# A change to a kernel

A Trainium2 kernel in Tile. Each change is traced through the code before it is run; then its result is given, and at the end why.

## The inputs

The reference program's inputs, by name, type and shape:

~~~text
x: float32 [128, 64, 512]
itok_B_1_198: int32 [128]
L0_cond_weights: float32 [200, 64, 64]
L0_ffn_W1: float32 [2048, 512]
L0_ffn_b1: float32 [2048]
L0_ffn_W2: float32 [512, 2048]
L0_ffn_b2: float32 [512]
~~~

## The kernel

This version passes the check below.

~~~python
from contextlib import ExitStack
import concourse.bass as bass
import concourse.tile as tile
from concourse import bass_isa, mybir
from concourse._compat import with_exitstack
from concourse.masks import make_identity
F32 = mybir.dt.float32
BF16 = mybir.dt.bfloat16
F32R = mybir.dt.float32r
F8 = mybir.dt.float8e4
I8 = mybir.dt.int8
I32 = mybir.dt.int32
AF = mybir.ActivationFunctionType
ALU = mybir.AluOpType
AX = mybir.AxisListType
PSUM = bass.MemoryType.PSUM
P = 128
THRESHOLD = 0.05
QMAX = 7.0
EPS = 1e-8
class InOrder:
    def __init__(self, tc, engine):
        self._tc, self._engine = tc, engine
    def __getattr__(self, name):
        make = getattr(self._engine, name)
        return lambda *args, **kw: self._tc.keep_in_program_order(make(*args, **kw))
@with_exitstack
def tile_cond_ternary_ffn(
    ctx: ExitStack,
    tc: tile.TileContext,
    x: bass.AP,
    conditions: bass.AP,
    weights: bass.AP,
    W1: bass.AP,
    b1: bass.AP,
    W2: bass.AP,
    b2: bass.AP,
    out: bass.AP,
):
    nc = tc.nc
    pe, act, dve, pool, sp = (
        InOrder(tc, e) for e in (nc.tensor, nc.scalar, nc.vector, nc.gpsimd, nc.sync)
    )
    B, C, T = x.shape
    S, _, D = weights.shape
    H = W1.shape[0]
    assert 2 * C == P and 2 * D == P and W1.shape[1] == T and C == D
    NT = T // P
    NH = H // P
    PAIRS = 4
    BLK = PAIRS * P
    NB = B // (2 * PAIRS)
    NG = 4
    GH = NH // NG
    WCH = GH * T
    LAG = 2
    const = ctx.enter_context(tc.tile_pool(name="const", bufs=1))
    big = ctx.enter_context(tc.tile_pool(name="big", bufs=22))
    gather = ctx.enter_context(tc.tile_pool(name="gather", bufs=PAIRS))
    half = ctx.enter_context(tc.tile_pool(name="half", bufs=6))
    ps_c = ctx.enter_context(tc.tile_pool(name="ps_c", bufs=2, space=PSUM))
    ps_h = ctx.enter_context(tc.tile_pool(name="ps_h", bufs=2, space=PSUM))
    ps_y = ctx.enter_context(tc.tile_pool(name="ps_y", bufs=1, space=PSUM))
    x_blk = x.rearrange("(n j p) c t -> n (p c) j t", j=PAIRS, p=2)
    out_blk = out.rearrange("(n j p) c t -> n (p c) j t", j=PAIRS, p=2)
    def pair_of_pairs(h):
        return slice(h * PAIRS // 2, (h + 1) * PAIRS // 2)
    def load_x(n):
        xt = big.tile([P, PAIRS, T], F32, tag="big", name=f"xt_{n}")
        for h in range(2):
            js = pair_of_pairs(h)
            sp.dma_start(out=xt[:, js, :], in_=x_blk[n][:, js, :])
        return xt
    first = big.tile([P, 5, max(B, P)], F32, tag="big", name="first")
    cond_i = first[:, 0, :B].bitcast(I32)
    sp.dma_start(out=cond_i, in_=conditions.partition_broadcast(P))
    nat1, nat2 = [], []
    for g in range(NG):
        w = big.tile([P, GH, T], F32, tag="big", name=f"nat1_{g}")
        rows1 = W1[g * GH * P : (g + 1) * GH * P, :].rearrange("(k p) t -> p k t", p=P)
        for ks in [slice(0, GH)] if g < NG - 1 else [slice(0, GH // 2), slice(GH // 2, GH)]:
            sp.dma_start(out=w[:, ks, :], in_=rows1[:, ks, :])
        nat1.append(w)
    x_next = load_x(0)
    b1n = first[:NH, 4, :P]
    sp.dma_start(out=b1n, in_=b1.rearrange("(k p) -> k p", p=P))
    for g in range(NG):
        w = big.tile([P, NT, GH * P], F32, tag="big", name=f"nat2_{g}")
        sp.dma_start(
            out=w,
            in_=W2[:, g * GH * P : (g + 1) * GH * P].rearrange("(i p) h -> p i h", p=P),
        )
        nat2.append(w)
    b2b = const.tile([P, T], F32)
    sp.dma_start(out=b2b, in_=b2.partition_broadcast(P))
    ident_b = const.tile([P, P], BF16)
    make_identity(nc, ident_b)
    ident_f = const.tile([P, P], F32)
    make_identity(nc, ident_f)
    ones_b = const.tile([P, P], BF16)
    pool.memset(ones_b, 1.0)
    ones_f = const.tile([P, P], F32)
    pool.memset(ones_f, 1.0)
    chan = const.tile([P, 1], I32)
    for h in range(2):
        pool.iota(chan[h * C : (h + 1) * C, :], pattern=[[0, 1]], base=0, channel_multiplier=1)
    chan_f = const.tile([P, 1], F32)
    dve.tensor_copy(chan_f, chan)
    rows = const.tile([P, B // 2], I32)
    cond_f = first[:, 1, :B]
    dve.tensor_copy(cond_f, cond_i)
    wrap = first[:, 2, :B]
    dve.tensor_scalar(wrap, cond_f, 0.0, float(S), ALU.is_lt, ALU.mult)
    dve.tensor_tensor(cond_f, cond_f, wrap, ALU.add)
    dve.tensor_scalar(cond_f, cond_f, 0.0, float(S - 1), ALU.max, ALU.min)
    cond_2 = cond_f.rearrange("p (j two) -> p j two", two=2)
    def half_of(h):
        return slice(h * C, (h + 1) * C)
    for h in range(2):
        dve.tensor_scalar(
            rows[half_of(h), :],
            cond_2[half_of(h), :, h],
            float(C),
            chan_f[half_of(h), :],
            ALU.mult,
            ALU.add,
        )
    table = weights.rearrange("s c d -> (s c) d")
    diag = const.tile([P, PAIRS, P], F32)
    pool.memset(diag, 0.0)
    def fetch(n, j):
        pair = n * PAIRS + j
        wg = gather.tile([P, D], F32, tag="wg", name=f"wg_{pair}")
        pool.indirect_dma_start(
            out=wg[:, :],
            out_offset=None,
            in_=table,
            in_offset=bass.IndirectOffsetOnAxis(ap=rows[:, pair : pair + 1], axis=0),
        )
        return wg
    def place(j, wg):
        for h in range(2):
            pool.tensor_copy(diag[half_of(h), j, h * D : (h + 1) * D], wg[half_of(h), :])
    def parts(n):
        return [big.tile([P, NT, BLK], F32R, tag="big", name=f"x{k}_{n}") for k in range(2)]
    def split(src, hi, lo, engine=dve):
        act.copy(hi, src)
        engine.tensor_tensor(lo, src, hi, ALU.subtract)
    def mix(xt, j, pc):
        for c in range(NT):
            pe.matmul(
                out=pc[:, c, :],
                lhsT=xt[:, j, c * P : (c + 1) * P],
                rhs=diag[:, j, :],
                start=True,
                stop=True,
            )
    def condition(n, j, xt, two):
        pc = ps_c.tile([P, NT, P], F32, tag="pc", name=f"pc_{n}_{j}")
        mix(xt, j, pc)
        split(pc, *(t[:, :, j * P : (j + 1) * P] for t in two))
    w1t = big.tile([P, NH, NT, P], F8, tag="big", name="w1t")
    w1t_f = w1t.rearrange("p h c k -> p h (c k)")
    w2t = big.tile([P, NH, T], F8, tag="big", name="w2t")
    def spread(top1, out, wide_top):
        dve.tensor_copy(wide_top, top1.to_broadcast([P, P]))
        tops = ps_c.tile([P, P], F32, tag="pc", name=f"tops_{out.name}")
        pe.transpose(tops, wide_top, ident_f)
        return tops
    def thresholds(w, top, room):
        top1 = const.tile([P, 1], F32, name=f"top1_{w}")
        dve.tensor_reduce(top1, top, AX.X, ALU.max)
        delta = const.tile([P, 1], F32, name=f"delta_{w}")
        tops = spread(top1, delta, room)
        yield
        dve.tensor_reduce(delta, tops, AX.X, ALU.max)
        dve.tensor_scalar(delta, delta, THRESHOLD, None, ALU.mult)
        minus = const.tile([P, 1], F32, name=f"minus_{w}")
        dve.tensor_scalar(minus, delta, -1.0, None, ALU.mult)
        yield delta, minus
    def alpha_of(w, sums, count):
        dve.tensor_scalar(count, count, 1.0, None, ALU.max)
        dve.reciprocal(count, count)
        alpha = const.tile([P, 1], F32, name=f"alpha_{w}")
        dve.tensor_tensor(alpha, sums, count, ALU.mult)
        return alpha
    def turn(dst, src, name):
        pt = ps_c.tile([P, len(src), NT, P], BF16, tag="pc", name=f"pt_{name}")
        for i, tiles in enumerate(src):
            for c, t in enumerate(tiles):
                pe.transpose(pt[:, i, c, :], t, ident_b)
        return lambda engine, dst=dst, i=slice(0, len(src)): (
            engine.copy(dst, pt[:, i], saturate=False)
            if engine is act
            else engine.tensor_copy(dst, pt[:, i], saturate=False)
        )
    def turn1(g, i, sign):
        hc = g * GH + 2 * i
        return turn(
            w1t[:, hc : hc + 2],
            [
                [sign[:, (2 * i + k) * T + c * P :][:, :P] for c in range(NT)]
                for k in range(2)
            ],
            f"1_{g}_{i}",
        )
    def turn2(g, i, sign):
        hc = g * GH + 2 * i
        return turn(
            w2t[:, hc : hc + 2].rearrange("p k (c d) -> p k c d", c=NT),
            [
                [sign[:, c * GH * P + (2 * i + k) * P :][:, :P] for c in range(NT)]
                for k in range(2)
            ],
            f"2_{g}_{i}",
        )
    def flat(w):
        return w.rearrange("p a b -> p (a b)")
    signs = [big.tile([P, 2, WCH], BF16, tag="big", name=f"signs_{i}") for i in range(2)]
    junk = big.tile([P, 2, WCH], BF16, tag="big", name="junk")
    above, above_last = junk[:, 0, :], junk[:, 1, :]
    top_1 = const.tile([P, NG + 1], F32)
    sums1 = const.tile([P, NG], F32)
    def sign1(g):
        act.activation(signs[g // 2][:, g % 2, :], flat(nat1[g]), AF.Sign)
    def abs1(g):
        if g == NG - 1:
            mags.append(big.tile([P, GH, T], F32, tag="big", name="mag"))
        else:
            mags.append(nat1[g])
        act.activation(flat(mags[g]), flat(nat1[g]), AF.Abs)
    mags = []
    idle = ps_h.tile([P, T], F32, tag="ph", name="idle")
    pool.memset(above[:, :T], 1.0)
    for _ in range(64):
        pe.matmul(out=idle, lhsT=ones_b, rhs=above[:, :T], start=True, stop=True)
    def largest1(i, w):
        dve.tensor_reduce(
            top_1[:, i : i + 1], flat(w), AX.X, ALU.max, apply_absolute_value=True
        )
    for g in range(NG - 1):
        largest1(g, nat1[g])
        sign1(g)
        abs1(g)
    for h in range(2):
        largest1(NG - 1 + h, nat1[NG - 1][:, h * GH // 2 : (h + 1) * GH // 2, :])
    fetched = [fetch(0, j) for j in range(PAIRS)]
    for j in range(PAIRS):
        place(j, fetched[j])
    fetched = [fetch(1, j) for j in range(PAIRS)]
    two_next = parts(0)
    pcs = []
    def mix0(j):
        pc = ps_y.tile([P, NT, P], F32, tag=f"py{j}", name=f"pc_0_{j}")
        mix(x_next, j, pc)
        pcs.append(pc)
    def hi0(j):
        act.copy(two_next[0][:, :, j * P : (j + 1) * P], pcs[j])
    def lo0(j):
        part = slice(j * P, (j + 1) * P)
        dve.tensor_tensor(
            two_next[1][:, :, part], pcs[j], two_next[0][:, :, part], ALU.subtract
        )
    find = thresholds("w1", top_1, first[:, 3, :P])
    next(find)
    delta1, minus1 = next(find)
    mix0(0)
    mix0(1)
    hi0(0)
    hi0(1)
    tern1 = {}
    def mask1(g):
        both = big.tile([P, 2, WCH], BF16, tag="big", name=f"tern1_{g}")
        dve.tensor_scalar(both[:, 0, :], flat(mags[g]), delta1, None, ALU.is_gt)
        tern1[g] = both
    def signed1(g):
        both = tern1[g]
        dve.tensor_tensor(
            both[:, 1, :], both[:, 0, :], signs[g // 2][:, g % 2, :], ALU.mult
        )
        return both[:, 1, :]
    def count1(g, number, first, final):
        for i in range(WCH // T):
            pe.matmul(
                out=number,
                lhsT=ones_b,
                rhs=tern1[g][:, 0, i * T : (i + 1) * T],
                start=(first and i == 0),
                stop=(final and i == WCH // T - 1),
            )
    def above1(g):
        act.activation(
            above, flat(mags[g]), AF.Relu, bias=minus1, accum_out=sums1[:, g : g + 1]
        )
    mask1(0)
    signed1(0)
    lo0(0)
    lo0(1)
    mix0(2)
    turned = turn1(0, 0, tern1[0][:, 1, :])
    mix0(3)
    pb = ps_c.tile([P, NH], F32, tag="pc", name="pb")
    pe.transpose(pb, b1n, ident_f[:NH, :NH])
    b1t = const.tile([P, NH], F32)
    w1f0 = big.tile([P, 4, NT, P], F32R, tag="big", name="w1f0")
    turned(act, w1f0[:, 0], 0)
    hi0(2)
    hi0(3)
    turned(act)
    sign1(3)
    lo0(2)
    lo0(3)
    dve.tensor_copy(b1t, pb)
    cond = {0: two_next}
    hidden = {}
    wide1 = {(0, 0): w1f0[:, 0]}
    wide2 = {}
    ypsum = {}
    ys = []
    ymax = const.tile([P, NB + 1, PAIRS], F32)
    alpha = {}
    def widen1(n, hc):
        w = w1f0[:, hc % 4] if n == 0 else w1f[:, hc % 2]
        pool.tensor_copy(w, w1t[:, hc])
        wide1[n, hc] = w
    def widen2(n, hc):
        if n == 0 and hc < NH - LAG:
            w = w2f0[0][:, hc % 4]
        elif n == NB - 1 and hc == NH - 1:
            w = w1f[:, 0].rearrange("p c h -> p (c h)")
        else:
            w = w2f[:, hc % 2]
        pool.tensor_copy(w, w2t[:, hc])
        wide2[n, hc] = w
    def layer1(n, hc, ph, pieces=1):
        w = wide1.pop((n, hc))
        for i in range(pieces):
            part = slice(i * BLK // pieces, (i + 1) * BLK // pieces)
            for c in range(NT):
                for k in range(2):
                    pe.matmul(
                        out=ph[:, part],
                        lhsT=w[:, c, :],
                        rhs=cond[n][k][:, c, part],
                        start=(c == 0 and k == 0),
                        stop=(c == NT - 1 and k == 1),
                    )
    def bend(n, hc, ph, two, hf, engine=dve):
        act.activation(hf, ph, AF.Gelu, bias=b1t[:, hc : hc + 1], scale=alpha[1])
        split(hf, *two, engine)
        hidden[n, hc] = two
    def layer2(n, hc, js=range(PAIRS)):
        two = hidden[n, hc]
        w = wide2[n, hc]
        if hc == 0:
            ypsum[n] = [
                ps_y.tile([P, T], F32, tag=f"py{j}", name=f"py{j}_{n}") for j in range(PAIRS)
            ]
        for j in js:
            for k in range(2):
                pe.matmul(
                    out=ypsum[n][j],
                    lhsT=two[k][:, j * P : (j + 1) * P],
                    rhs=w,
                    start=(hc == 0 and k == 0),
                    stop=(hc == NH - 1 and k == 1),
                )
    def result(n, j):
        if j == 0:
            ys.append(big.tile([P, PAIRS, T], F32, tag="big", name=f"y{n}"))
        dve.scalar_tensor_tensor(
            ys[n][:, j, :], ypsum[n][j], alpha[2], b2b, ALU.mult, ALU.add
        )
    def largest(n, j):
        dve.tensor_reduce(
            ymax[:, n, j : j + 1], ys[n][:, j, :], AX.X, ALU.max, apply_absolute_value=True
        )
    waiting = {}
    pairs0 = {}
    ring = big.tile([P, 4, BLK], F32, tag="big", name="ring")
    def early(hc):
        slot = (hc + 1) % 5
        if slot < 2:
            ph = ps_h.tile([P, BLK], F32, tag="ph", name=f"ph_0_{hc}")
        else:
            ph = ps_y.tile([P, BLK], F32, tag=f"py{slot - 2}", name=f"ph_0_{hc}")
        layer1(0, hc, ph, 2 if hc == 0 else 1)
        waiting[hc] = ph
    def early_bend(hc):
        if hc % 2 == 0:
            pairs0[hc // 2] = big.tile([P, 2, 2, BLK], F32R, tag="big", name=f"h_{hc}")
        h = pairs0[hc // 2]
        bend(
            0,
            hc,
            waiting.pop(hc),
            [h[:, hc % 2, k, :] for k in range(2)],
            ring[:, hc % 4, :],
            pool if hc % 2 == 0 and hc < 10 else dve,
        )
    def alpha_1():
        total = ps_c.tile([P, NG], F32, tag="pc", name="total1")
        pe.matmul(out=total, lhsT=ones_f, rhs=sums1, start=True, stop=True)
        count = const.tile([P, 1], F32, name="count1")
        dve.tensor_reduce(count, number, AX.X, ALU.add)
        count_last = const.tile([P, 1], F32, name="count1_last")
        dve.tensor_reduce(count_last, number_last, AX.X, ALU.add)
        kept = const.tile([P, 1], F32, name="kept1")
        dve.tensor_reduce(kept, total, AX.X, ALU.add)
        dve.scalar_tensor_tensor(kept, count, delta1, kept, ALU.mult, ALU.add)
        dve.tensor_tensor(count, count, count_last, ALU.add)
        alpha[1] = alpha_of("w1", kept, count)
    top_2 = const.tile([P, NG], F32)
    delta = []
    signs2 = {}
    sums2 = const.tile([P, 2, NG], F32)
    def largest2(g):
        dve.tensor_reduce(
            top_2[:, g : g + 1], flat(nat2[g]), AX.X, ALU.max, apply_absolute_value=True
        )
    def signed2(g):
        delta2, minus2 = delta
        both = big.tile([P, 2, WCH], BF16, tag="big", name=f"tern2_{g}")
        signs2[g] = both
        dve.tensor_scalar(both[:, 0, :], flat(nat2[g]), minus2, None, ALU.is_lt)
        yield
        dve.scalar_tensor_tensor(
            both[:, 1, :], flat(nat2[g]), delta2, both[:, 0, :], ALU.is_gt, ALU.subtract
        )
        yield
    def sum2(g):
        both = signs2[g]
        act.activation(
            both[:, 0, :], both[:, 1, :], AF.Square, accum_out=sums2[:, 1, g : g + 1]
        )
        dve.tensor_tensor_reduce(
            out=flat(nat2[g]),
            in0=flat(nat2[g]),
            in1=both[:, 1, :],
            scale=1.0,
            scalar=0.0,
            op0=ALU.mult,
            op1=ALU.add,
            accum_out=sums2[:, 0, g : g + 1],
        )
    def alpha_2():
        total = ps_c.tile([P, 2, NG], F32, tag="pc", name="total2")
        pe.matmul(
            out=total.rearrange("p a g -> p (a g)"),
            lhsT=ones_f,
            rhs=sums2.rearrange("p a g -> p (a g)"),
            start=True,
            stop=True,
        )
        both = const.tile([P, 2], F32, name="both2")
        dve.tensor_reduce(both, total, AX.X, ALU.add)
        alpha[2] = alpha_of("w2", both[:, 0:1], both[:, 1:2])
    widen1(0, 1)
    early(0)
    mask1(1)
    turned = turn1(0, 1, tern1[0][:, 1, :])
    turned(act)
    widen1(0, 2)
    number = ps_y.tile([P, T], F32, tag="py3", name="number")
    count1(0, number, True, False)
    signed1(1)
    abs1(3)
    mask1(2)
    above1(0)
    above1(1)
    early(1)
    turned = turn1(1, 0, tern1[1][:, 1, :])
    count1(1, number, False, False)
    widen1(0, 3)
    mask1(3)
    turned(act)
    above1(2)
    early(2)
    widen1(0, 4)
    dve.tensor_tensor_reduce(
        out=above_last,
        in0=flat(mags[3]),
        in1=tern1[3][:, 0, :],
        scale=1.0,
        scalar=0.0,
        op0=ALU.mult,
        op1=ALU.add,
        accum_out=sums1[:, 3:4],
    )
    turned = turn1(1, 1, tern1[1][:, 1, :])
    count1(2, number, False, True)
    number_last = ps_c.tile([P, T], F32, tag="pc", name="number_last")
    count1(3, number_last, True, True)
    early(3)
    turned(dve)
    widen1(0, 5)
    for j in range(PAIRS):
        place(j, fetched[j])
    alpha_1()
    signed1(2)
    early(4)
    largest2(0)
    early_bend(0)
    x_next = load_x(1)
    two_next = parts(1)
    find = thresholds("w2", top_2, above.bitcast(F32)[:, :P])
    made = {}
    w2f0 = []
    puts = {}
    def put(key):
        puts.pop(key)(act)
    def ahead(hc):
        if hc in (6, 7):
            puts[hc] = turn1(2, hc - 6, tern1[2][:, 1, :])
        if hc in (10, 11):
            puts[hc] = turn1(3, hc - 10, tern1[3][:, 1, :])
        if hc == 14:
            puts["2a"] = turn2(0, 0, signs2[0][:, 1, :])
        if hc == 15:
            puts["2b"] = turn2(0, 1, signs2[0][:, 1, :])
    def behind(hc):
        if hc in (6, 8, 10, 11):
            put({8: 7}.get(hc, hc))
        if hc in (5, 6, 8):
            largest2({5: 1, 6: 2, 8: 3}[hc])
        if hc == 7:
            signed1(3)
        if hc == 10:
            next(find)
            delta.extend(next(find))
            made[0] = signed2(0)
            next(made[0])
        if hc == 11:
            next(made[0])
        if hc == 14:
            put("2a")
        if hc == 15:
            w2f0.append(big.tile([P, 4, T], F32R, tag="big", name="w2f0"))
            widen2(0, 0)
    for hc in range(5, NH):
        ahead(hc)
        early(hc)
        if hc + 1 < NH:
            widen1(0, hc + 1)
        early_bend(hc - 4)
        behind(hc)
    widen2(0, 1)
    early_bend(NH - 4)
    early_bend(NH - 3)
    put("2b")
    made[1] = signed2(1)
    next(made[1])
    early_bend(NH - 2)
    next(made[1])
    early_bend(NH - 1)
    for hc in range(NH - LAG):
        if hc + 2 < NH - LAG:
            widen2(0, hc + 2)
        layer2(0, hc)
        g, i = divmod(hc, GH)
        if g + 1 < NG and i in (1, 2):
            turn2(g + 1, i - 1, signs2[g + 1][:, 1, :])(act)
        if g + 2 < NG:
            if i == 0:
                made[g + 2] = signed2(g + 2)
            if i in (0, 2):
                next(made[g + 2])
        if hc in (1, 3, 5, 7):
            condition(1, hc // 2, x_next, two_next)
        if 8 <= hc < 8 + NG:
            sum2(hc - 8)
    cond[1] = two_next
    w1f = half.tile([P, 2, NT, P], F32R, tag="half", name="w1f")
    w2f = half.tile([P, 2, T], F32R, tag="half", name="w2f")
    hf = half.tile([P, 2, BLK], F32, tag="half", name="hf")
    widen1(1, 0)
    widen2(0, NH - LAG)
    steps = [(n, hc) for n in range(NB) for hc in range(NH)]
    again = []
    dying = [flat(t).bitcast(F32).rearrange("p (j t) -> p j t", j=PAIRS) for t in (w1t_f, w2t)]
    def lend(t, n, hc):
        if n == NB - 1 and hc % (NH // PAIRS) == NH // PAIRS - 1:
            j = hc // (NH // PAIRS)
            sp.dma_start(out=dying[t][:, j, :], in_=x_blk[3 + t][:, j, :])
    for s in range(NH, len(steps)):
        n, hc = steps[s]
        if s + 1 < len(steps):
            widen1(*steps[s + 1])
            lend(0, *steps[s + 1])
        widen2(*steps[s + 1 - LAG])
        lend(1, *steps[s + 1 - LAG])
        if n + 1 < NB:
            if hc == 0:
                x_next = load_x(n + 1)
                two_next = parts(n + 1)
                fetched = []
            if 2 <= hc < 2 + PAIRS:
                fetched.append(fetch(n + 1, hc - 2))
            if 7 <= hc < 7 + PAIRS:
                place(hc - 7, fetched[hc - 7])
        if n == NB - 1 and hc < 3:
            again.append(load_x(hc))
        ph = ps_h.tile([P, BLK], F32, tag="ph", name=f"ph_{n}_{hc}")
        layer1(n, hc, ph)
        two = half.tile([P, 2, BLK], F32R, tag="half", name=f"h_{n}_{hc}")
        bend(n, hc, ph, [two[:, k, :] for k in range(2)], hf[:, hc % 2, :])
        if n + 1 < NB and 8 <= hc < 8 + PAIRS:
            condition(n + 1, hc - 8, x_next, two_next)
            cond[n + 1] = two_next
        if hc == LAG:
            for j in range(PAIRS):
                largest(n - 1, j)
        if s == len(steps) - 1:
            break
        if s == NH + 1:
            alpha_2()
        layer2(*steps[s - LAG])
        if steps[s - LAG][1] == NH - 1:
            for j in range(PAIRS):
                result(n - 1, j)
    n = NB - 1
    widen2(n, NH - 1)
    lend(1, n, NH - 1)
    again += [t for t in dying]
    for _ in range(2):
        again.append(load_x(len(again)))
    dve.tensor_reduce(
        ymax[:, NB, 0:1], ymax[:, : NB - 1].rearrange("p n j -> p (n j)"), AX.X, ALU.max
    )
    for j in range(PAIRS):
        for hc in range(NH - 1 - LAG, NH):
            layer2(n, hc, [j])
        y = ypsum[n][j]
        dve.scalar_tensor_tensor(y, y, alpha[2], b2b, ALU.mult, ALU.add)
        dve.tensor_reduce(
            ymax[:, n, j : j + 1], y, AX.X, ALU.max, apply_absolute_value=True
        )
    ymax1 = const.tile([P, 1], F32)
    dve.tensor_reduce(
        ymax1, ymax.rearrange("p n j -> p (n j)")[:, n * PAIRS : NB * PAIRS + 1], AX.X, ALU.max
    )
    scale = const.tile([P, 1], F32, name="scale")
    tops = spread(ymax1, scale, diag[:, 0, :])
    dve.tensor_reduce(scale, tops, AX.X, ALU.max)
    dve.tensor_scalar(scale, scale, 1.0 / QMAX, EPS, ALU.mult, ALU.add)
    inverse = const.tile([P, 1], F32)
    dve.reciprocal(inverse, scale)
    halves = []
    for i in range(6):
        m, h = len(again) + i // 2, i % 2
        xt = half.tile([P, PAIRS // 2, T], F32, tag="half", name=f"xt_{m}_{h}")
        sp.dma_start(out=xt, in_=x_blk[m][:, pair_of_pairs(h), :])
        halves.append(xt)
    xs = [[xt[:, pair_of_pairs(h), :] for h in range(2)] for xt in again]
    xs += [halves[i : i + 2] for i in (0, 2, 4)]
    quant = flat(diag).bitcast(I8).rearrange("p (k t) -> p k t", k=PAIRS)
    AHEAD = len(xs)
    for n in range(NB):
        while len(xs) < min(AHEAD + 3 * n // 2, NB):
            xt = load_x(len(xs))
            xs.append([xt[:, pair_of_pairs(h), :] for h in range(2)])
        for h in range(2):
            q = quant[:, h * PAIRS // 2 : (h + 1) * PAIRS // 2, :]
            if n < NB - 1:
                y = res = ys[n][:, pair_of_pairs(h), :]
                act.activation(flat(q), flat(y), AF.Identity, scale=inverse)
                dve.scalar_tensor_tensor(
                    flat(y), flat(q), scale, flat(xs[n][h]), ALU.mult, ALU.add
                )
            else:
                res = xs[n][h]
                for k in range(PAIRS // 2):
                    y = ypsum[n][h * PAIRS // 2 + k]
                    act.activation(q[:, k, :], y, AF.Identity, scale=inverse)
                    dve.scalar_tensor_tensor(
                        res[:, k, :], q[:, k, :], scale, res[:, k, :], ALU.mult, ALU.add
                    )
            pool.dma_start(out=out_blk[n][:, pair_of_pairs(h), :], in_=res)
_INS = [
    "x",
    "itok_B_1_198",
    "L0_cond_weights",
    "L0_ffn_W1",
    "L0_ffn_b1",
    "L0_ffn_W2",
    "L0_ffn_b2",
]
def kernel(**inputs):
    import numpy as np
    import concourse.bacc as bacc
    from concourse.bass_utils import run_bass_kernel_spmd
    nc = bacc.Bacc("TRN2", target_bir_lowering=False, num_devices=1)
    arrays, args = {}, []
    for name in _INS:
        a = np.ascontiguousarray(inputs[name])
        arrays[f"in_{name}"] = a
        args.append(
            nc.dram_tensor(
                f"in_{name}", a.shape, mybir.dt.from_np(a.dtype), kind="ExternalInput"
            ).ap()
        )
    shape = inputs["x"].shape
    args.append(nc.dram_tensor("out_0", shape, F32, kind="ExternalOutput").ap())
    with tile.TileContext(nc) as tc:
        tile_cond_ternary_ffn(tc, *args)
    r = run_bass_kernel_spmd(nc, [arrays], core_ids=[0])
    return r.results[0]["out_0"]
~~~

## The check

Each version is built for the chip and then run in the instruction-level simulator with its race detector on. The run must end, and the outputs must be finite and agree with the reference within bounds. A version can fail by a data race, a semaphore race, a deadlock, NaN or inf, wrong values, a read of memory that it has not written, or a refusal by the build. The simulator fills memory that was never written with NaN and refuses most reads of bytes that still belong to an earlier tile. Tile gives a tile its slot at its first write; tiles of one tag take their slots in the order in which the code first writes them, while other ready work may be reordered; a deadlock over slots is found when the kernel is built. The race detector takes semaphore waits and drains, with what follows from them, as order. Queue order serves between TensorE's matmuls and transposes, except in the row-tile case below; on another engine it does not order a compute instruction's write after an earlier compute instruction's read, whatever the distance. It also counts as data races, when nothing orders them, two engines on one PSUM bank and 32-partition quadrant, reads included; two matmuls from different row tiles of one tiling mode into one bank and quadrant; and two Pool instructions in which different Q7 cores both read or both write the same 16 partitions, the cores being counted from each operand's start partition. A wait on an engine's compute instruction covers its earlier compute instructions. Most reads of SBUF or PSUM bytes last written under another tensor's name are refused, padding included.

## Change 1, to the kernel above

~~~diff
--- before.py
+++ after.py
@@ -54,10 +54,12 @@
     GH = NH // NG
     WCH = GH * T
     LAG = 2
+    SEVEN = range(2, 12)
+    HALF = BLK // 2
     const = ctx.enter_context(tc.tile_pool(name="const", bufs=1))
-    big = ctx.enter_context(tc.tile_pool(name="big", bufs=22))
+    big = ctx.enter_context(tc.tile_pool(name="big", bufs=20))
     gather = ctx.enter_context(tc.tile_pool(name="gather", bufs=PAIRS))
-    half = ctx.enter_context(tc.tile_pool(name="half", bufs=6))
+    half = ctx.enter_context(tc.tile_pool(name="half", bufs=10))
     ps_c = ctx.enter_context(tc.tile_pool(name="ps_c", bufs=2, space=PSUM))
     ps_h = ctx.enter_context(tc.tile_pool(name="ps_h", bufs=2, space=PSUM))
     ps_y = ctx.enter_context(tc.tile_pool(name="ps_y", bufs=1, space=PSUM))
@@ -70,7 +72,13 @@
         for h in range(2):
             js = pair_of_pairs(h)
             sp.dma_start(out=xt[:, js, :], in_=x_blk[n][:, js, :])
+        return [xt[:, pair_of_pairs(h), :] for h in range(2)]
+    def half_x(n, h):
+        xt = half.tile([P, PAIRS // 2, T], F32, tag="half", name=f"xt_{n}_{h}")
+        sp.dma_start(out=xt, in_=x_blk[n][:, pair_of_pairs(h), :])
         return xt
+    def split_x(n):
+        return [half_x(n, h) for h in range(2)]
     first = big.tile([P, 5, max(B, P)], F32, tag="big", name="first")
     cond_i = first[:, 0, :B].bitcast(I32)
     sp.dma_start(out=cond_i, in_=conditions.partition_broadcast(P))
@@ -150,7 +158,7 @@
         for c in range(NT):
             pe.matmul(
                 out=pc[:, c, :],
-                lhsT=xt[:, j, c * P : (c + 1) * P],
+                lhsT=xt[j // 2][:, j % 2, c * P : (c + 1) * P],
                 rhs=diag[:, j, :],
                 start=True,
                 stop=True,
@@ -302,8 +310,9 @@
     pb = ps_c.tile([P, NH], F32, tag="pc", name="pb")
     pe.transpose(pb, b1n, ident_f[:NH, :NH])
     b1t = const.tile([P, NH], F32)
-    w1f0 = big.tile([P, 4, NT, P], F32R, tag="big", name="w1f0")
-    turned(act, w1f0[:, 0], 0)
+    wf1 = [half.tile([P, 2, NT, P], F32R, tag="half", name=f"wf1_{i}") for i in range(2)]
+    w1f = [wf1[i // 2][:, i % 2] for i in range(4)]
+    turned(act, w1f[0], 0)
     hi0(2)
     hi0(3)
     turned(act)
@@ -313,23 +322,23 @@
     dve.tensor_copy(b1t, pb)
     cond = {0: two_next}
     hidden = {}
-    wide1 = {(0, 0): w1f0[:, 0]}
+    wide1 = {(0, 0): w1f[0]}
     wide2 = {}
     ypsum = {}
     ys = []
     ymax = const.tile([P, NB + 1, PAIRS], F32)
     alpha = {}
     def widen1(n, hc):
-        w = w1f0[:, hc % 4] if n == 0 else w1f[:, hc % 2]
+        w = w1f[hc % 4] if n == 0 else w1f[hc % 2]
         pool.tensor_copy(w, w1t[:, hc])
         wide1[n, hc] = w
     def widen2(n, hc):
         if n == 0 and hc < NH - LAG:
-            w = w2f0[0][:, hc % 4]
+            w = w2f[hc % 4]
         elif n == NB - 1 and hc == NH - 1:
-            w = w1f[:, 0].rearrange("p c h -> p (c h)")
+            w = flat(w1f[0])
         else:
-            w = w2f[:, hc % 2]
+            w = w2f[hc % 2]
         pool.tensor_copy(w, w2t[:, hc])
         wide2[n, hc] = w
     def layer1(n, hc, ph, pieces=1):
@@ -347,8 +356,15 @@
                     )
     def bend(n, hc, ph, two, hf, engine=dve):
         act.activation(hf, ph, AF.Gelu, bias=b1t[:, hc : hc + 1], scale=alpha[1])
-        split(hf, *two, engine)
+        if engine is None:
+            act.copy(two[0], hf)
+            open_low[n, hc] = lambda: dve.tensor_tensor(two[1], hf, two[0], ALU.subtract)
+        else:
+            split(hf, *two, engine)
         hidden[n, hc] = two
+    open_low = {}
+    def low(n, hc):
+        open_low.pop((n, hc), lambda: None)()
     def layer2(n, hc, js=range(PAIRS)):
         two = hidden[n, hc]
         w = wide2[n, hc]
@@ -377,7 +393,8 @@
         )
     waiting = {}
     pairs0 = {}
-    ring = big.tile([P, 4, BLK], F32, tag="big", name="ring")
+    rings = [half.tile([P, 2, BLK], F32, tag="half", name=f"ring_{i}") for i in range(2)]
+    ring = [rings[i // 2][:, i % 2, :] for i in range(4)]
     def early(hc):
         slot = (hc + 1) % 5
         if slot < 2:
@@ -395,7 +412,7 @@
             hc,
             waiting.pop(hc),
             [h[:, hc % 2, k, :] for k in range(2)],
-            ring[:, hc % 4, :],
+            ring[hc % 4],
             pool if hc % 2 == 0 and hc < 10 else dve,
         )
     def alpha_1():
@@ -503,9 +520,10 @@
     early_bend(0)
     x_next = load_x(1)
     two_next = parts(1)
+    wf2 = [half.tile([P, 2, T], F32R, tag="half", name=f"wf2_{i}") for i in range(2)]
+    w2f = [wf2[i // 2][:, i % 2, :] for i in range(4)]
     find = thresholds("w2", top_2, above.bitcast(F32)[:, :P])
     made = {}
-    w2f0 = []
     puts = {}
     def put(key):
         puts.pop(key)(act)
@@ -535,7 +553,6 @@
         if hc == 14:
             put("2a")
         if hc == 15:
-            w2f0.append(big.tile([P, 4, T], F32R, tag="big", name="w2f0"))
             widen2(0, 0)
     for hc in range(5, NH):
         ahead(hc)
@@ -570,11 +587,124 @@
         if 8 <= hc < 8 + NG:
             sum2(hc - 8)
     cond[1] = two_next
-    w1f = half.tile([P, 2, NT, P], F32R, tag="half", name="w1f")
-    w2f = half.tile([P, 2, T], F32R, tag="half", name="w2f")
-    hf = half.tile([P, 2, BLK], F32, tag="half", name="hf")
+    x_next, two_next, fetched = [], [], []
+    hf = ring
     widen1(1, 0)
     widen2(0, NH - LAG)
+    w1p = w1t_f.rearrange("p (k two) m -> p k two m", two=2)
+    a11, a12 = w1p[:, :, 0, : 2 * P], w1p[:, :, 0, 2 * P :]
+    a21, a22 = w1p[:, :, 1, : 2 * P], w1p[:, :, 1, 2 * P :]
+    extra = {}
+    def combine():
+        w1s = big.tile([P, NH // 2, 4, 2 * P], F8, tag="big", name="w1s")
+        extra["w1s"] = w1s
+        s1, s2, s4, s3 = (w1s[:, :, i, :] for i in range(4))
+        for out, in0, in1, op in (
+            (s1, a21, a22, ALU.add),
+            (s2, s1, a11, ALU.subtract),
+            (s4, a12, s2, ALU.subtract),
+            (s3, a11, a21, ALU.subtract),
+        ):
+            dve.tensor_tensor(out, in0, in1, op, saturate=False)
+            yield
+    def groups(k):
+        w1s = extra["w1s"]
+        return (
+            ((0, 0, T, w1t_f[:, 2 * k]),),
+            ((1, 0, T // 2, w1s[:, k, 0]), (1, T // 2, T, w1t_f[:, 2 * k + 1, T // 2 :])),
+            ((2, 0, T, flat(w1s[:, k, 1:3])),),
+            ((3, 0, T // 2, w1s[:, k, 3]),),
+        )
+    def widen7(k, g):
+        for i, lo, hi, src in groups(k)[g]:
+            pool.tensor_copy(flat(w1f[i])[:, lo:hi], src)
+    def parts7(n):
+        return (
+            big.tile([P, 2, NT, HALF], F32R, tag="big", name=f"xb_{n}"),
+            [big.tile([P, 4, 2, HALF], F32R, tag="big", name=f"xt{k}_{n}") for k in range(2)],
+            half.tile([P, 2, 2, HALF], F32R, tag="half", name=f"xl_{n}"),
+        )
+    def condition7(n, j, xt, two):
+        xb, xts, xl = two
+        cols = slice(j * C, (j + 1) * C)
+        pc = ps_c.tile([P, NT, P], F32, tag="pc", name=f"pc_{n}_{j}")
+        mix(xt, j, pc)
+        act.copy(xb[:, 0, :, cols], pc[:, :, :C])
+        act.copy(xl[:, 0, :, cols], pc[:, 2:, C:])
+        t, b12 = extra["t"], extra["b12"]
+        act.copy(b12, pc[:, :2, C:])
+        dve.tensor_tensor(t[:, 0], b12, pc[:, :2, :C], ALU.subtract)
+        dve.tensor_tensor(t[:, 2], pc[:, 2:, C:], b12, ALU.subtract)
+        dve.tensor_tensor(t[:, 1], pc[:, 2:, C:], t[:, 0], ALU.subtract)
+        dve.tensor_tensor(t[:, 3], pc[:, 2:, :C], t[:, 1], ALU.subtract)
+        dve.tensor_tensor(xb[:, 1, :, cols], pc[:, :, :C], xb[:, 0, :, cols], ALU.subtract)
+        dve.tensor_tensor(xl[:, 1, :, cols], pc[:, 2:, C:], xl[:, 0, :, cols], ALU.subtract)
+        t8 = t.rearrange("p a c d -> p (a c) d")
+        hi, lo = (x.rearrange("p a c d -> p (a c) d")[:, :, cols] for x in xts)
+        act.copy(hi, t8)
+        dve.tensor_tensor(lo, t8, hi, ALU.subtract)
+    def product(out, w, b, first):
+        for c in range(2):
+            for k in range(2):
+                pe.matmul(
+                    out=out,
+                    lhsT=w[:, c, :],
+                    rhs=b[k][:, c, :],
+                    start=(first and c == 0 and k == 0),
+                    stop=(c == 1 and k == 1),
+                    skip_group_check=True,
+                )
+    def seven(n, k, behind, second):
+        xb, xts, xl = cond[n]
+        b11, b21 = [xb[:, i, :2] for i in range(2)], [xb[:, i, 2:] for i in range(2)]
+        b22 = [xl[:, i] for i in range(2)]
+        t1, t2, t3, t4 = ([x[:, q] for x in xts] for q in range(4))
+        x, y = extra["xy"] if k % 2 == 0 else extra["xy"][::-1]
+        x, y = x[:, :HALF], y[:, :HALF]
+        z = extra["z"]
+        p4, p5 = z[:, :HALF], z[:, HALF:]
+        def tokens(t):
+            return t.rearrange("p (j h d) -> p h j d", j=PAIRS, h=2)
+        def turned(t):
+            return t.rearrange("p (j d) -> p j d", j=PAIRS)
+        chunks = []
+        for i in range(2):
+            two = half.tile([P, 2, BLK], F32R, tag="half", name=f"h_{n}_{2 * k + i}")
+            chunks.append([two[:, q, :] for q in range(2)])
+        ha, hb = hf[0], hf[1]
+        ha_2, hb_2 = tokens(ha), tokens(hb)
+        behind(0)
+        product(x, w1f[0][:, :2], b11, True)
+        act.copy(ha_2[:, 0], turned(x))
+        product(y, w1f[0][:, 2:], b21, True)
+        behind(1)
+        dve.tensor_tensor(ha_2[:, 0], turned(y), ha_2[:, 0], ALU.add)
+        product(p5, w1f[1][:, :2], t1, True)
+        product(p4, w1f[1][:, 2:], t4, False)
+        behind(2)
+        act.copy(hb_2, z.rearrange("p (h j d) -> p h j d", h=2, j=PAIRS))
+        second(0)
+        product(x, w1f[2][:, :2], t2, False)
+        act.copy(ha_2[:, 1], turned(x))
+        second(1)
+        second(2)
+        product(p5, w1f[2][:, 2:], b22, False)
+        dve.tensor_tensor(ha_2[:, 1], turned(p5), ha_2[:, 1], ALU.add)
+        bend(n, 2 * k, ha, chunks[0], ha, None)
+        behind(3)
+        second(3)
+        second(4)
+        product(x, w1f[3][:, :2], t3, False)
+        dve.tensor_tensor(
+            hb_2, turned(x).unsqueeze(1).to_broadcast([P, 2, PAIRS, C]), hb_2, ALU.add
+        )
+        low(n, 2 * k)
+        behind(4)
+        for i in range(5, 8):
+            second(i)
+        def later():
+            bend(n, 2 * k + 1, hb, chunks[1], hb, None)
+        return later
     steps = [(n, hc) for n in range(NB) for hc in range(NH)]
     again = []
     dying = [flat(t).bitcast(F32).rearrange("p (j t) -> p j t", j=PAIRS) for t in (w1t_f, w2t)]
@@ -582,46 +712,125 @@
         if n == NB - 1 and hc % (NH // PAIRS) == NH // PAIRS - 1:
             j = hc // (NH // PAIRS)
             sp.dma_start(out=dying[t][:, j, :], in_=x_blk[3 + t][:, j, :])
-    for s in range(NH, len(steps)):
+    def eight(s):
         n, hc = steps[s]
         if s + 1 < len(steps):
-            widen1(*steps[s + 1])
-            lend(0, *steps[s + 1])
+            ahead = steps[s + 1]
+            if ahead[0] not in SEVEN:
+                widen1(*ahead)
+                lend(0, *ahead)
+            else:
+                for g in (2, 3, 0):
+                    widen7(0, g)
         widen2(*steps[s + 1 - LAG])
         lend(1, *steps[s + 1 - LAG])
         if n + 1 < NB:
             if hc == 0:
-                x_next = load_x(n + 1)
-                two_next = parts(n + 1)
-                fetched = []
+                x_next.append(load_x(n + 1) if n + 1 < NB - 1 else split_x(n + 1))
+                two_next.append(parts7(n + 1) if n + 1 in SEVEN else parts(n + 1))
             if 2 <= hc < 2 + PAIRS:
                 fetched.append(fetch(n + 1, hc - 2))
             if 7 <= hc < 7 + PAIRS:
-                place(hc - 7, fetched[hc - 7])
-        if n == NB - 1 and hc < 3:
-            again.append(load_x(hc))
+                place(hc - 7, fetched[hc - 7 - PAIRS])
+        if n == NB - 1 and hc == 0:
+            again.append(load_x(0))
+        if n == NB - 1 and hc in (1, 2):
+            again.append(split_x(hc))
         ph = ps_h.tile([P, BLK], F32, tag="ph", name=f"ph_{n}_{hc}")
         layer1(n, hc, ph)
         two = half.tile([P, 2, BLK], F32R, tag="half", name=f"h_{n}_{hc}")
-        bend(n, hc, ph, [two[:, k, :] for k in range(2)], hf[:, hc % 2, :])
+        bend(n, hc, ph, [two[:, k, :] for k in range(2)], hf[hc % 2])
+        if s + 1 < len(steps) and steps[s + 1][0] in SEVEN and n not in SEVEN:
+            widen7(0, 1)
         if n + 1 < NB and 8 <= hc < 8 + PAIRS:
-            condition(n + 1, hc - 8, x_next, two_next)
-            cond[n + 1] = two_next
+            (condition7 if n + 1 in SEVEN else condition)(n + 1, hc - 8, x_next[-1], two_next[-1])
+            cond[n + 1] = two_next[-1]
         if hc == LAG:
             for j in range(PAIRS):
                 largest(n - 1, j)
+        if n + 1 == SEVEN[0]:
+            if hc == 2:
+                mixed = half.tile([P, 2, BLK], F32, tag="half", name="mixed")
+                extra["t"] = mixed[:, 0].rearrange("p (a c d) -> p a c d", a=4, c=2)
+                extra["b12"] = mixed[:, 1, : 2 * C].rearrange("p (c d) -> p c d", c=2)
+                extra["making"] = combine()
+            if hc in (3, 4, 5, 6):
+                next(extra["making"])
         if s == len(steps) - 1:
-            break
+            return
         if s == NH + 1:
             alpha_2()
         layer2(*steps[s - LAG])
         if steps[s - LAG][1] == NH - 1:
             for j in range(PAIRS):
                 result(n - 1, j)
+    def pair(n, k, finish):
+        s = n * NH + 2 * k
+        ahead = (k + 1) % (NH // 2)
+        leaves = ahead == 0 and n + 1 not in SEVEN
+        before = steps[s - 2], steps[s - 1]
+        def second(i):
+            layer2(*before[i // PAIRS], [i % PAIRS])
+            if before[1][1] == NH - 1 and i >= PAIRS:
+                result(n - 1, i - PAIRS)
+        def behind(i):
+            if i == 0:
+                finish()
+                widen2(*before[1])
+                if k == 0:
+                    x_next.append(load_x(n + 1))
+                    two_next.append(parts7(n + 1) if n + 1 in SEVEN else parts(n + 1))
+            if i == 1:
+                low(*before[1])
+                if leaves:
+                    widen1(n + 1, 0)
+                else:
+                    widen7(ahead, 0)
+            if i == 2:
+                if not leaves:
+                    widen7(ahead, 1)
+                if k in (0, 1):
+                    for j in (2 * k, 2 * k + 1):
+                        fetched.append(fetch(n + 1, j))
+                if k in (2, 3):
+                    for j in (2 * k - 4, 2 * k - 3):
+                        place(j, fetched[j - PAIRS])
+            if i == 3:
+                widen2(*steps[s])
+                if not leaves:
+                    widen7(ahead, 2)
+            if i == 4:
+                if not leaves:
+                    widen7(ahead, 3)
+                if 3 <= k < 3 + PAIRS:
+                    make = condition7 if n + 1 in SEVEN else condition
+                    make(n + 1, k - 3, x_next[-1], two_next[-1])
+                    cond[n + 1] = two_next[-1]
+                if k in (1, 2):
+                    for j in (2 * k - 2, 2 * k - 1):
+                        largest(n - 1, j)
+        return seven(n, k, behind, second)
+    s = NH
+    finish = None
+    while s < len(steps):
+        n, hc = steps[s]
+        if n in SEVEN:
+            if s == SEVEN[0] * NH:
+                extra["xy"] = [ps_h.tile([P, BLK], F32, tag="ph", name=f"xy_{i}") for i in range(2)]
+                extra["z"] = ps_c.tile([P, BLK], F32, tag="pc", name="z")
+            finish = pair(n, hc // 2, finish or (lambda: None))
+            s += 2
+        else:
+            if finish is not None:
+                finish()
+                low(*steps[s - 1])
+                finish = None
+            eight(s)
+            s += 1
     n = NB - 1
     widen2(n, NH - 1)
     lend(1, n, NH - 1)
-    again += [t for t in dying]
+    again += [[t[:, pair_of_pairs(h), :] for h in range(2)] for t in dying]
     for _ in range(2):
         again.append(load_x(len(again)))
     dve.tensor_reduce(
@@ -645,20 +854,12 @@
     dve.tensor_scalar(scale, scale, 1.0 / QMAX, EPS, ALU.mult, ALU.add)
     inverse = const.tile([P, 1], F32)
     dve.reciprocal(inverse, scale)
-    halves = []
-    for i in range(6):
-        m, h = len(again) + i // 2, i % 2
-        xt = half.tile([P, PAIRS // 2, T], F32, tag="half", name=f"xt_{m}_{h}")
-        sp.dma_start(out=xt, in_=x_blk[m][:, pair_of_pairs(h), :])
-        halves.append(xt)
-    xs = [[xt[:, pair_of_pairs(h), :] for h in range(2)] for xt in again]
-    xs += [halves[i : i + 2] for i in (0, 2, 4)]
+    xs = again + [split_x(len(again) + i) for i in range(3)]
     quant = flat(diag).bitcast(I8).rearrange("p (k t) -> p k t", k=PAIRS)
     AHEAD = len(xs)
     for n in range(NB):
         while len(xs) < min(AHEAD + 3 * n // 2, NB):
-            xt = load_x(len(xs))
-            xs.append([xt[:, pair_of_pairs(h), :] for h in range(2)])
+            xs.append(load_x(len(xs)))
         for h in range(2):
             q = quant[:, h * PAIRS // 2 : (h + 1) * PAIRS // 2, :]
             if n < NB - 1:
~~~

### Trace

**Step 1. The hunks in order.**
- `SEVEN = range(2, 12)` and `HALF` are added. `big` goes from 22 to 20 slots of 8 KiB, and `half` from 6 to 10 slots of 4 KiB.
- `load_x` returns two half views, and `half_x`/`split_x` put x in `half`. `mix` indexes `xt[j // 2][:, j % 2, ...]`.
- `w1f0`, `ring` and `w2f0` leave `big` and become `wf1`, `rings` and `wf2`, two `half` tiles each. They are seen as `w1f[0..3]`, `ring[0..3]` and `w2f[0..3]`.
- `widen1`/`widen2` index these lists. `bend` with `engine=None` defers the low part to `low`.
- New helpers are `combine`, `groups`, `widen7`, `parts7`, `condition7`, `product` and `seven`. They form two hidden chunks by seven half-size products in `xy` (ps_h) and `z` (ps_c).
- The loop is split into `eight(s)` and `pair(n, k, finish)`, and the tail uses `split_x`.

**Step 2. Sizes.** The code fits T = 512, NT = 4, H = 2048, NH = 16, C = 64, BLK = 512 and HALF = 256. NB is read as 16. `big` shrinks by 16 KiB and `half` grows by 16 KiB, so the pool total is unchanged. `xb` is 2·4·256·4 = 8192 bytes, each `xt{k}` is 8192, `w1s` is 8·4·256 = 8192, and `xl` and `mixed` are 4096. All fit their slots.

**Step 3. Does `big` run out at 20?** At n = 10: ys 10, `w1t`, `w2t`, `w1s`, parts7(10) 3, x 1, parts7(11) 3 make 20. At n = 11: 11 + 3 + 3 + 1 + 2 = 20. At n = 13: 13 + 2 + 2 + 1 + 2 = 20. At n = 14, x sits in `half`: 14 + 2 + 2 + 2 = 20. At n = 15: 15 + 2 + 2 + 1 = 20, where `load_x(0)` waits only for parts(14), whose last reader is earlier in the code. In block 0, layer 2 at hc = 1 frees `h_0` before `condition(1, 0, ...)` writes parts(1): 19 to 20 are held. No cycle appears.

**Step 4. Does `half` run out at 10?** After block 0, `ring[2..3]` and `w2f[2..3]` have no more users. `wf1` 2, `ring_0`, `wf2_0` and `mixed` make 5, and two `xl` make 7. Three remain for h. In `seven`, h(2k-2), h(2k-1) and h(2k) overlap until `second(3)`, so three suffice. At n = 15: 3 long-lived, 4 halves of x and 3 h tiles make 10. The six final halves take the slots freed by those six others. This closes.

**Step 5. Is the seven-product algebra right?** `combine` gives S1 = A21+A22, S2 = S1-A11, S4 = A12-S2 and S3 = A11-A21. `condition7` gives t1 = B12-B11, t3 = B22-B12, t2 = B22-t1 and t4 = B21-t2. The first output is A11·B11 + A12·B21. The second is U2 + P5 + S4·B22, with U2 = P1 + S2·t2. `hb` takes U3 + A22·t4 and U3 + P5. These are the four blocks. The integers in `w1s` stay within ±4 and are exact in fp8. `groups` puts S1|A22 in `w1f[1]`, S2|S4 in `w1f[2]` and S3 in `w1f[3]`, as `seven` reads them.

**Step 6. PSUM bits.** `product(p5, ..., True)` starts the group in z, and `product(p4, ..., False)` finds clear bits in the other columns and overwrites. The Trainium skill's PSUM page states this idiom: `first_mm` only on the first matmul in that bank, with disjoint columns. x holds only one group after its start. Each DVE subtraction has at most one PSUM input, since `b12` is copied to SBUF first. Closed.

**Step 7. Weight buffers of layer 1.** `widen7(ahead, 0)` in `behind(1)` follows both products that read `w1f[0]`. Group 1 follows p5 and p4, group 2 follows the second p5 product, and group 3 follows the t3 product. On entry at s = 31, `widen7(0, g)` for 2, 3, 0 leaves `w1f[1]` alone until `layer1(1, 15)` has been emitted; then `widen7(0, 1)` comes. Closed by order.

**Step 8. Weight buffers of layer 2.** `widen2` for n from 1 to 14 takes `w = w2f[hc % 2]`. In `pair`, `before = steps[s - 2], steps[s - 1]`, and `second(i)` runs `layer2(*before[i // PAIRS], [i % PAIRS])`, so i = 0..3 read the even chunk from `w2f[0]`. `behind(3)` runs `widen2(*steps[s])`, also an even chunk, into `w2f[0]`. Which comes first? In `seven` the lines are `second(0)`, `second(1)`, `second(2)`, then `bend(...)`, `behind(3)`, `second(3)`, `second(4)`.

First trip, s = 32: `before[0]` is (1, 14), widened into `w2f[0]` by `eight(31)`. After j = 0, 1, 2, `behind(3)` writes W2 rows of chunk 0 into `w2f[0]`. `second(3)` then multiplies hidden (1, 14) for j = 3 by `wide2[1, 14]`, the same view, now holding chunk 0.

Middle trip, n = 5, k = 4: `before[0]` is (5, 6) and `steps[s]` is (5, 8); j = 3 of chunk 6 meets the weights of chunk 8. Last trip, n = 11, k = 7: chunk 12 meets chunk 14. Tile orders the matmul after the copy because the code does, so this is a wrong product, not a race. No line restores the old weights.

**Step 9. The odd side.** `widen2(*before[1])` in `behind(0)` writes `w2f[1]` after the previous pair's `second(7)`, so it is clean. `finish` and `low(*before[1])` precede `second(4)`, and the low part reads `hb` before `hb_2` is rewritten. `fetched[j - PAIRS]` picks the last four. These close.

**Step 10. Size of the error.** For j = 3, eight of sixteen hidden chunks use another chunk's ternary rows through most of ten blocks. The affected y values are off by about their own size, and `ymax`, hence `scale`, may move too. All values stay finite.

**Step 11. Weighing.** Slot counts are tight but close, and no unordered access was found. The builder's acceptance of `saturate=False` on `tensor_tensor` is not settled by the printed lines. The overwrite of `w2f[0]` by `behind(3)` before `second(3)` is met on every schedule. The forecast is a run that ends with finite, wrong outputs.

Verdict before the run: it gives wrong values (chance of passing: 5 in 100).

### Result

The version read memory that it had not written, or went out of bounds.

~~~text
RuntimeError: Attempt to read data for psum tensor py0_2_1595 (id: 83) accessed memory that's potentially conflicting with
  - py0_2_1563 (line 373, id: 80)
~~~

## Trying a fix

The message sets two tensors named `py0_2` on the same bytes: the one read, py0_2_1595 (id 83), and py0_2_1563 (line 373, id 80). In `pair(2, 1, ...)`, `before[0]` is (2, 0), and `second(0)` to `second(3)` each call `layer2(2, 0, [j])`. Each call meets `if hc == 0:` and replaces all of `ypsum[2]`. Chunk 0 of j = 0 goes into the first `py0_2`; chunk 1 accumulates into the fourth, likely ids 80 and 83. The change's single-j calls set this off. The list must be made once per block; the guard in `layer2` serves every caller. Step 8's separate fault also needs mending: `behind(3)` overwrites `w2f[0]` before `second(3)` reads it, so the two calls must change places.

~~~diff
--- before.py
+++ after.py
@@ -369,5 +369,5 @@
         two = hidden[n, hc]
         w = wide2[n, hc]
-        if hc == 0:
+        if n not in ypsum:
             ypsum[n] = [
                 ps_y.tile([P, T], F32, tag=f"py{j}", name=f"py{j}_{n}") for j in range(PAIRS)
@@ -692,6 +692,6 @@
         dve.tensor_tensor(ha_2[:, 1], turned(p5), ha_2[:, 1], ALU.add)
         bend(n, 2 * k, ha, chunks[0], ha, None)
+        second(3)
         behind(3)
-        second(3)
         second(4)
         product(x, w1f[3][:, :2], t3, False)
~~~

One `ypsum[n]` now serves all sixteen chunks and `result`, and chunk 0 still starts each of its four banks. The last reader of the old even weights precedes their overwrite. No tile is added, and the previous block's results are emitted before the next `py` tiles are written, so slots should close. The remaining risk is what the early stop hid: the `z` bank's written bits, or an access the detector refuses later. Chance of passing: 85 in 100.

The patched version passed the check.

The pass confirms that the run with both hunks ends with outputs within bounds; it was not run on a chip, and neither hunk was run alone. The guard cures the split allocation. The swap gives up the copy into `w2f[0]` ahead of `second(3)`, an order that the old weights cannot allow. The printed code shows no further place to mend. No try guessed at left-out lines.

## Why change 1 failed

The deciding rule is the check's: most reads of SBUF or PSUM bytes last written under another tensor's name are refused, even where the slot is the same. Before the change chunk 0 came in one call with all columns, and the tail's single-column calls start at chunk 13.

A chip would likely be unharmed by this fault: each tag has one slot of one bank, and the Trainium skill's PSUM page says a matmul without `first_mm` adds where the bit is set. Not run. The overwrite of `w2f[0]` is another matter: Tile keeps the order of the code, and that order itself was wrong.

The trace in hindsight. No step visited `layer2`'s allocation. Step 6 followed start flags only for x and z, and step 8 quoted `layer2(*before[i // PAIRS], [i % PAIRS])` for its weights alone, tacitly assuming that four single-column calls equal one full call. Running `pair(2, 1)` with hc = 0 through `if hc == 0:` would have shown four sets of tiles and, at `second(4)`, a `start` that is false on a fresh name.

Step 8's own finding holds for the failing version; the patched version puts `second(3)` ahead of `behind(3)`. That overwrite comes earlier, already at `pair(2, 0)`, but a wrong value shows only when outputs are compared, whereas the refused read stops the run. Step 11 knew of that overwrite alone, so its forecast of a run that ends with finite, wrong outputs was false. That the overwrite alone would fail the value check was not run.

To carry over. When a call that covered all columns is split into one call per column, rerun every side effect in the callee, above all a tile allocation guarded only by the chunk index, and check that each later accumulation lands in the tile whose group was started.
